# A change to a kernel

A Trainium2 kernel in Tile. Each change is traced through the code before it is run; then its result is given, and at the end why.

## The inputs

From the reference program:

~~~python
kernel_name = 'mk_conv_preact_d2_conv_nchw256_f8a961'
def setup_inputs(seed: int = 0):
    np.random.seed(seed)
    _w = jnp.asarray
    def _rec_inputs():
        import jax
        import jax.numpy as jnp
        _gk = jax.random.key(seed)
        x = -0.0002928 + 1 * jax.random.normal(jax.random.fold_in(_gk, 1), (4, 256, 64, 64), jnp.float32)
        return x
    x = _rec_inputs()
    def _L0_conv_setup():
        import jax, jax.numpy as jnp
        import numpy as np
        from jax import lax
        NUM_HEADS = 8
        HEAD_DIM = 32
        DIM = NUM_HEADS * HEAD_DIM
        SR = 2
        B, H, W = (4, 64, 64)
        key = jax.random.key(seed)
        ks = jax.random.split(key, 6)
        x = jax.random.normal(ks[0], (B, DIM, H, W), dtype=jnp.float32)
        Wq = jax.random.normal(ks[1], (DIM, DIM), dtype=jnp.float32) * (1.0 / np.sqrt(DIM))
        Wk = jax.random.normal(ks[2], (DIM, DIM, SR, SR), dtype=jnp.float32) * (1.0 / np.sqrt(DIM * SR * SR))
        Wv = jax.random.normal(ks[3], (DIM, DIM, SR, SR), dtype=jnp.float32) * (1.0 / np.sqrt(DIM * SR * SR))
        rel_h = jax.random.normal(ks[4], (1, NUM_HEADS, HEAD_DIM, 1, H // SR), dtype=jnp.float32)
        rel_w = jax.random.normal(ks[5], (1, NUM_HEADS, HEAD_DIM, W // SR, 1), dtype=jnp.float32)
        return {'x': x, 'Wq': Wq, 'Wk': Wk, 'Wv': Wv, 'rel_h': rel_h, 'rel_w': rel_w}
    _L0_conv_all = _L0_conv_setup()
    _L0_conv_in = {k: v for k, v in _L0_conv_all.items() if k in ('Wq', 'Wk', 'Wv', 'rel_h', 'rel_w', )}
    del _L0_conv_all
    def _L1_conv_setup():
        import jax, jax.numpy as jnp
        import numpy as np
        from jax import lax
        DIM = 256
        NUM_HEADS = 8
        AREA = 4
        HEAD_DIM = DIM // NUM_HEADS
        def _conv1x1(x, w, b):
            return jnp.einsum('bchw,oc->bohw', x, w) + b[None, :, None, None]
        def _dwconv7(x, w, b):
            y = lax.conv_general_dilated(x, w, window_strides=(1, 1), padding=[(3, 3), (3, 3)], dimension_numbers=('NCHW', 'OIHW', 'NCHW'), feature_group_count=x.shape[1])
            return y + b[None, :, None, None]
        key = jax.random.key(seed)
        ks = jax.random.split(key, 7)
        B, C, H, W = (4, DIM, 64, 64)
        x = jax.random.normal(ks[0], (B, C, H, W), dtype=jnp.float32)
        s = 0.02
        w_qkv = jax.random.normal(ks[1], (3 * C, C), dtype=jnp.float32) * s
        b_qkv = jnp.zeros((3 * C,), dtype=jnp.float32)
        w_pe = jax.random.normal(ks[2], (C, 1, 7, 7), dtype=jnp.float32) * s
        b_pe = jnp.zeros((C,), dtype=jnp.float32)
        w_proj = jax.random.normal(ks[3], (C, C), dtype=jnp.float32) * s
        b_proj = jnp.zeros((C,), dtype=jnp.float32)
        return {'x': x, 'w_qkv': w_qkv, 'b_qkv': b_qkv, 'w_pe': w_pe, 'b_pe': b_pe, 'w_proj': w_proj, 'b_proj': b_proj}
    _L1_conv_all = _L1_conv_setup()
    _L1_conv_in = {k: v for k, v in _L1_conv_all.items() if k in ('w_qkv', 'b_qkv', 'w_pe', 'b_pe', 'w_proj', 'b_proj', )}
    del _L1_conv_all
    return {
        "x": x,
        "L0_conv_Wq": _L0_conv_in["Wq"],
        "L0_conv_Wk": _L0_conv_in["Wk"],
        "L0_conv_Wv": _L0_conv_in["Wv"],
        "L0_conv_rel_h": _L0_conv_in["rel_h"],
        "L0_conv_rel_w": _L0_conv_in["rel_w"],
        "L1_conv_w_qkv": _L1_conv_in["w_qkv"],
        "L1_conv_b_qkv": _L1_conv_in["b_qkv"],
        "L1_conv_w_pe": _L1_conv_in["w_pe"],
        "L1_conv_b_pe": _L1_conv_in["b_pe"],
        "L1_conv_w_proj": _L1_conv_in["w_proj"],
        "L1_conv_b_proj": _L1_conv_in["b_proj"],
    }
~~~

## The kernel

This version passes the check below. Parts that the changes do not touch are left out, as marked.

~~~python
from collections import deque
from contextlib import ExitStack
import concourse.bass as bass
import concourse.tile as tile
from concourse import mybir
from concourse.masks import make_identity
from concourse._compat import with_exitstack
FP = mybir.dt.float32
I32 = mybir.dt.int32
AF = mybir.ActivationFunctionType
ALU = mybir.AluOpType
AX = mybir.AxisListType
P = 128
B, C, HH, WW = 4, 256, 64, 64
N = HH * WW
CT = C // P
NH, HD = 8, 32
NAREA = 4
TA = N // NAREA
RA = HH // NAREA
MK = 1024
NKT = MK // P
CH = 512
NCH = N // CH
RC = CH // WW
HALO = 3
# ... lines 27 to 38 stand in the diff
    ctx: ExitStack,
    tc: tile.TileContext,
    x: bass.AP,
    wq0: bass.AP,
    wk0: bass.AP,
    wv0: bass.AP,
    relh: bass.AP,
    relw: bass.AP,
    wqkv: bass.AP,
    bqkv: bass.AP,
    wpe: bass.AP,
    bpe: bass.AP,
    wproj: bass.AP,
    bproj: bass.AP,
    out: bass.AP,
    bad: bass.AP,
):
    nc = tc.nc
    V, S, G, T = nc.vector, nc.scalar, nc.gpsimd, nc.tensor
    const = ctx.enter_context(tc.tile_pool(name="const", bufs=1))
    pool = ctx.enter_context(tc.tile_pool(name="work", bufs=1))
    psum = ctx.enter_context(tc.tile_pool(name="psum", bufs=1, space=bass.MemoryType.PSUM))
    dram = ctx.enter_context(tc.tile_pool(name="dram", bufs=1, space=bass.MemoryType.DRAM))
# ... lines 62 to 76 stand in the diff
    wk0_sb = const.tile([P, CT, 4, C], FP, name="wk0_sb")
    wv0_sb = const.tile([P, CT, 4, C], FP, name="wv0_sb")
    wqkv_sb = const.tile([P, CT, 3, C], FP, name="wqkv_sb")
    wp_sb = const.tile([P, CT, C], FP, name="wp_sb")
    nc.sync.dma_start(wk0_sb, wk0.rearrange("(t p) k o -> p t k o", p=P))
    nc.sync.dma_start(wv0_sb, wv0.rearrange("(t p) k o -> p t k o", p=P))
    nc.sync.dma_start(wq0_sb, wq0.rearrange("(t p) o -> p t o", p=P))
    relh_sb = const.tile([P, CT, 32], FP, name="relh_sb")
    relw_sb = const.tile([P, CT, 32], FP, name="relw_sb")
    nc.sync.dma_start(relh_sb, relh.rearrange("(t p) j -> p t j", p=P))
# ... lines 87 to 94 stand in the diff
    nc.sync.dma_start(bpe_sb, bpe.rearrange("(t p) -> p t", p=P))
    bproj_sb = const.tile([P, CT], FP, name="bproj_sb")
    nc.sync.dma_start(bproj_sb, bproj.rearrange("(t p) -> p t", p=P))
    bpv_sb = const.tile([P, CT], FP, name="bpv_sb")
    V.tensor_add(bpv_sb, bpe_sb, bqkv_sb[:, 2, :])
    gmat = const.tile([P, P // 8, 8], FP, name="gmat")
    G.memset(gmat, 0.125)
    G.affine_select(
        out=gmat, in_=gmat, compare_op=ALU.is_ge, fill=0.0, base=0,
        pattern=[[-8, P // 8], [0, 8]], channel_multiplier=1,
    )
    G.affine_select(
        out=gmat, in_=gmat, compare_op=ALU.is_ge, fill=0.0, base=7,
        pattern=[[8, P // 8], [0, 8]], channel_multiplier=-1,
    )
    gmat = gmat.rearrange("p g e -> p (g e)")
    neghalf = const.tile([P, CT], FP, name="neghalf")
    G.memset(neghalf, -0.5)
    ones = const.tile([P, HD], FP, name="ones")
# ... lines 114 to 119 stand in the diff
            cols = slice(HD * i, HD * i + HD)
            T.matmul(out[cols, :], lhsT=lhsT[:, cols], rhs=rhs, start=start, stop=stop)
    def ps_pair(name):
        return psum.tile([P, 2, CH], FP, tag="s", name=name, bufs=3)
    plan = {}
    def at(g, j, f):
        g, j = g + int(j // NKT), int(j % NKT)
        plan.setdefault((g, j), []).append(f)
    side = deque()
# ... lines 129 to 133 left out
    def need(made, key):
        while key not in made:
            advance()
        return made[key]
    stats, norms = {}, {}
    def stats_of(key):
        if key not in stats:
            stats[key] = pool.tile([P, CT, NCH, 6], FP, tag="st", name=f"st_{key[0]}{key[1]}", bufs=2)
        return stats[key]
    def plan_norm(key, g, j):
        name = f"{key[0]}{key[1]}"
        made = {}
        def aggregate():
            for tag, cols in (("mv", 2), ("gmean", 1), ("dev", 1), ("gvar", 1)):
                shape = [P, CT, cols] if cols > 1 else [P, CT]
                made[tag] = pool.tile(shape, FP, tag=tag, name=f"{tag}_{name}", bufs=2)
            mv = made["mv"]
            for t in range(CT):
                V.bn_aggr(out=mv[:, t, :], in_=stats[key][:, t].rearrange("p c s -> p (c s)"))
        def means():
            mv, mean, dev = made["mv"], made["gmean"], made["dev"]
            ps = ps_pair(f"gm_{name}")[:, 0, :CT]
            T.matmul(ps, lhsT=gmat, rhs=mv[:, :, 0], start=True, stop=True)
            S.copy(mean, ps)
            V.tensor_sub(dev, mv[:, :, 0], mean)
            V.tensor_mul(dev, dev, dev)
            V.tensor_add(dev, dev, mv[:, :, 1])
        def variances():
# ... lines 162 to 168 stand in the diff
            G.tensor_scalar(shift, shift, -1.0, None, ALU.mult)
            norms[key] = shift, rstd
        at(g, j, aggregate)
        at(g, j + 1, means)
        at(g, j + 3, variances)
    def normalize(key, dst, src, t):
        shift, rstd = norms[key]
        S.activation(dst, src, AF.Identity, bias=shift[:, t : t + 1], scale=rstd[:, t : t + 1])
    qs, ks, vs, atts, dens, avs = {}, {}, {}, {}, {}, {}
    def k_tile(key):
        return pool.tile([P, 2, MK], FP, tag="k", name="k_" + "_".join(map(str, key)), bufs=2)
    def v_tile(key):
# ... lines 181 to 187 stand in the diff
            T.matmul(
                pairs[h // 2][:, h % 2, :], lhsT=k[rows, unit[0], j * P : (j + 1) * P], rhs=q[rows, :],
                start=True, stop=True,
            )
        for i in range(2):
            S.activation(p[i], pairs[i], AF.Exp, scale=SCALE)
        return p
    def weighted(unit, j, p, av):
        v = unit[3]()
        for h in range(4):
            T.matmul(
# ... lines 199 to 211 stand in the diff
        few = pool.tile([P, 2, CH // HD], FP, tag="few", name="few", bufs=2)
# ... lines 213 to 219 stand in the diff
            V.tensor_reduce(sums[:, 1, g : g + 1], rb, AX.X, ALU.add)
            return
        nc.sync.dma_start(rows, den_sb[0:P:HD, :])
        nc.sync.dma_start(few[:, 0, :], rows.rearrange("h (q n) -> (h q) n", n=CH // HD))
        made = {}
        def reciprocals():
            rb = made["rb"] = pool.tile([P, CH], FP, tag="rb", name="rb", bufs=1)
            recs = dram.tile([4, CH], FP, tag="recs", name=f"recs_{g}", bufs=4)
            V.reciprocal(few[:, 1, :], few[:, 0, :])
            V.tensor_reduce(sums[:, :, g], few, AX.X, ALU.add)
            nc.sync.dma_start(recs.rearrange("h (q n) -> (h q) n", n=CH // HD), few[:, 1, :])
            for h in range(4):
# ... lines 232 to 239 stand in the diff
        return atts[key]
    def plan_a(b, u, prep):
        key = ("A", b)
        areas = {}
        seen = {}
        def look(c):
            seen[c] = first[c] if b == 0 else load_chunk(b, c, "xs")
        def add_stats(c):
            for t in range(CT):
                V.bn_stats(out=stats_of(key)[:, t, c, :], in_=seen[c][:, t, :])
        taps = {}
        def load(a):
            areas[a] = [first[2 * a + half] if b == 0 else load_chunk(b, 2 * a + half, "xa") for half in range(2)]
        def make_taps(a):
            h = pool.tile([P, CT, TA], FP, tag="h", name=f"taps_{b}_{a}", bufs=3)
            taps[a] = h.rearrange("p t (u w n) -> p t u w n", u=2, w=2)
            for half, part in enumerate(areas.pop(a)):
                pixels = part.rearrange("p t (i u j w) -> p t u w i j", u=2, w=2, j=32)
                for t in range(CT):
                    for i in range(2):
                        normalize(
                            key,
                            taps[a][:, t, i, :, P * half : P * half + P].rearrange("p w (i j) -> p w i j", j=32),
                            pixels[:, t, i], t,
                        )
        def make_k(a):
            if a == 0:
                taps["k"] = k_tile(key)
            k, ps = taps["k"], ps_pair(f"k0ps_{b}_{a}")
            for qd in range(2):
                for n in range(8):
                    t, i, w = n // 4, n // 2 % 2, n % 2
                    product(
                        ps[:, qd, :256], lhsT=wk0_sb[:, t, 2 * i + w, qd * P : (qd + 1) * P],
                        rhs=taps[a][:, t, i, w], start=(n == 0), stop=(n == 7),
                    )
                    if n == 3 or n == 7 and qd == 0:
                        yield
            S.copy(k[:, :, a * 256 : (a + 1) * 256], ps[:, :, :256])
            if a == NAREA - 1:
                for qd in range(2):
                    rows = k[:, qd, :].rearrange("p (i j) -> p i j", j=32)
                    V.tensor_add(rows, rows, relh_sb[:, qd : qd + 1, :].to_broadcast([P, 32, 32]))
                    V.tensor_add(rows, rows, relw_sb[:, qd, :].unsqueeze(2).to_broadcast([P, 32, 32]))
                ks[key] = k
        def make_v(a):
            if a == 0:
                taps["v"] = v_tile(key)
            v, ps = taps["v"], ps_pair(f"v0ps_{b}_{a}")
            for m in range(2):
                for n in range(8):
                    t, i, w = n // 4, n // 2 % 2, n % 2
                    product(
                        ps[:, m, :C], lhsT=taps[a][:, t, i, w, m * P : (m + 1) * P],
                        rhs=wv0_sb[:, t, 2 * i + w, :], start=(n == 0), stop=(n == 7),
                    )
                    if n == 3 or n == 7 and m == 0:
                        yield
            S.copy(v[:, 2 * a : 2 * a + 2, :], ps[:, :, :C])
            if a == NAREA - 1:
                vs[key] = v
        for c in range(NCH):
            at(prep + c // 2, 4 * (c % 2), lambda c=c: look(c))
            at(prep + c // 2, 4 * (c % 2) + 3, lambda c=c: add_stats(c))
        plan_norm(key, prep + 4, 1)
        for a in range(NAREA):
            g = u - NAREA + a
            at(g - 1, 2, lambda a=a: load(a))
            at(g - 1, 5, lambda a=a: make_taps(a))
            at(g, 0, lambda a=a: make_k(a))
            at(g, 3, lambda a=a: make_v(a))
# ... lines 311 to 316 left out
        def make_q(c):
            hq = hqs.pop(c)
            q = pool.tile([P, 2, CH], FP, tag="q", name=f"q0_{b}_{c}", bufs=2)
            ps = ps_pair(f"q0ps_{b}_{c}")
            for qd in range(2):
# ... lines 322 to 326 left out
                if qd == 0:
                    yield
            S.copy(q, ps)
            qs["A", b, c] = q
        def load_residual(c):
            xcs[c] = load_chunk(b, c, "xc")
        def add_residual(c):
            V.tensor_add(xcs[c], xcs[c], atts["A", b, c])
        def store_chunk(c):
            xc = xcs.pop(c)
            for t in range(CT):
                V.bn_stats(out=stats_of(("B", b))[:, t, c, :], in_=xc[:, t, :])
            nc.sync.dma_start(xmid[b][c], xc)
        for c in range(NCH):
            g = u + 2 * c
            at(g - 2, 4, lambda c=c: fetch(c))
            at(g - 1, 1, lambda c=c: norm_chunk(c))
            at(g - 1, 4, lambda c=c: make_q(c))
            at(g + 2, 4, lambda c=c: load_residual(c))
            at(g + 3, 4, lambda c=c: add_residual(c))
            at(g + 3, 5, lambda c=c: store_chunk(c))
        return [
            (
                n % 2,
                lambda n=n: need(qs, ("A", b, n // 2))[:, n % 2, :],
                lambda: need(ks, key),
                lambda: need(vs, key),
                lambda n=n: att_of(("A", b, n // 2)),
# ... lines 355 to 357 left out
    def plan_b(b, u):
        key = ("B", b)
        hs = {}
        def load(a):
            hs[a] = pool.tile([P, CT, TA], FP, tag="h", name=f"h1_{b}_{a}", bufs=3)
            for half in range(2):
                nc.sync.dma_start(hs[a][:, :, half * CH : (half + 1) * CH], xmid[b][2 * a + half])
        def norm(a):
# ... lines 366 to 368 left out
        def make_k(a, qd):
            if qd == 0:
                kvs["k"] = k_tile(("B", b, a))
            k, ps = kvs["k"], ps_pair(f"k1ps_{b}_{a}_{qd}")
            for half in range(2):
# ... lines 374 to 378 left out
                if half == 0:
                    yield
            S.activation(
                k[:, qd, :].rearrange("p (h n) -> p h n", h=2), ps, AF.Identity, bias=bqkv_sb[:, 1, qd : qd + 1]
            )
            if qd == 1:
                ks["B", b, a] = k
        def make_v(a, half):
            if half == 0:
                kvs["v"] = v_tile(("B", b, a))
            v, ps = kvs["v"], ps_pair(f"v1ps_{b}_{a}_{half}").rearrange("p k (m c) -> p (k m) c", m=2)
            for m in range(4):
# ... lines 391 to 396 left out
                if m == 1:
                    yield
            S.copy(v[:, 4 * half : 4 * half + 4, :], ps)
            if half == 1:
                vs["B", b, a] = v
        def make_q(c):
            q = pool.tile([P, 2, CH], FP, tag="q", name=f"q1_{b}_{c}", bufs=2)
            ps = ps_pair(f"q1ps_{b}_{c}")
            for qd in range(2):
# ... lines 406 to 411 left out
                if qd == 0:
                    yield
            for qd in range(2):
                S.activation(q[:, qd, :], ps[:, qd, :], AF.Identity, bias=bqkv_sb[:, 0, qd : qd + 1])
            qs["B", b, c] = q
        for a in range(NAREA):
            g = u + 4 * a
            at(g - 6, 3, lambda a=a: load(a))
            at(g - 5, 2, lambda a=a: norm(a))
            for qd in range(2):
                at(g - 4, 1 + 4 * qd, lambda a=a, qd=qd: make_k(a, qd))
            for half in range(2):
                at(g - 2 - half, 1, lambda a=a, half=half: make_v(a, 1 - half))
# ... lines 425 to 440 stand in the diff
                    product(
                        ps[:, to, :], lhsT=wp_sb[:, t, to * P : (to + 1) * P], rhs=cv[:, t, :],
# ... lines 443 to 461 stand in the diff
                lambda n=n: need(qs, ("B", b, n // 2))[:, n % 2, :],
                lambda n=n: need(ks, ("B", b, n // 4)),
                lambda n=n: need(vs, ("B", b, n // 4)),
                lambda n=n: att_of(("B", b, n // 2)),
# ... lines 466 to 471 stand in the diff
            made["h"] = chunk_tile(f"hv_{b}_{c}")
            nc.sync.dma_start(made["h"], xmid[b][c])
        def norm():
# ... lines 475 to 481 stand in the diff
                    product(
                        ps[:, t, :], lhsT=wqkv_sb[:, tt, 2, t * P : (t + 1) * P], rhs=h[:, tt, :],
                        start=(tt == 0), stop=(tt == CT - 1),
                    )
# ... lines 486 to 536 stand in the diff
        u = i * UNITS
        if layer == "A":
            units += plan_a(b, u, u - UNITS)
            ends[b] = u + UNITS
# ... lines 541 to 556 stand in the diff
    def do(g, j):
        for f in plan.pop((g, j), []):
            task = f()
            if task is not None:
                side.append(task)
    for g, j in sorted(k for k in plan if k[0] < 0):
        do(g, j)
        while side:
            advance()
    engines = mybir.EngineType
# ... lines 567 to 595 stand in the diff
        g, j = divmod(now[0], NKT)
        if now[0] < last:
            if j == 0:
# ... lines 599 to 605 stand in the diff
        if before is not None:
            weighted(*before)
            if j == 0:
                avs[g - 1] = pool.tile([P, CH], FP, tag="av", name="av_sb", bufs=2)
                S.copy(avs[g - 1], before[3])
        before = None
        if now[0] < last:
            if j == 0:
                av = psum.tile([P, CH], FP, tag="av", name="av", bufs=1)
            sum_up(g, j, ps)
            before = units[g], j, ps[j], av
# ... lines 617 to 623 stand in the diff
    ps = ps_pair("count")[0:1, 0, 0:1]
    T.matmul(ps, lhsT=least, rhs=ones[:, 0:1], start=True, stop=True)
    V.tensor_scalar(bad, ps, -1.0, float(P), ALU.mult, ALU.add)
class PairUnit:
    def __init__(self, group, qd, s):
        self.group, self.qd, self.s = group, qd, s
@with_exitstack
def general_path(
    ctx: ExitStack,
    tc: tile.TileContext,
    x: bass.AP,
    wq0: bass.AP,
    wk0: bass.AP,
    wv0: bass.AP,
    relh: bass.AP,
    relw: bass.AP,
    wqkv: bass.AP,
    bqkv: bass.AP,
    wpe: bass.AP,
    bpe: bass.AP,
    wproj: bass.AP,
    bproj: bass.AP,
    out: bass.AP,
):
    nc = tc.nc
    V, S, G, T = nc.vector, nc.scalar, nc.gpsimd, nc.tensor
    const = ctx.enter_context(tc.tile_pool(name="gconst", bufs=1))
    pool = ctx.enter_context(tc.tile_pool(name="gwork", bufs=1))
    psum = ctx.enter_context(tc.tile_pool(name="gpsum", bufs=1, space=bass.MemoryType.PSUM))
    xv = x.rearrange("b (t p) n -> b p t n", p=P)
    ov = out.rearrange("b (t p) n -> b p t n", p=P)
    def load_x(b):
        tiles = []
        for a in range(NAREA):
            xt = pool.tile([P, CT, TA], FP, tag="x", name=f"x_{a}", bufs=5)
            nc.sync.dma_start(xt, xv[bass.ds(b, 1)].rearrange("o p t n -> p (o t) n")[:, :, a * TA : (a + 1) * TA])
            tiles.append(xt)
        return tiles
    wq0_sb = const.tile([P, CT, C], FP, name="wq0_sb")
    wk0_sb = const.tile([P, CT, 4, C], FP, name="wk0_sb")
    wv0_sb = const.tile([P, CT, 4, C], FP, name="wv0_sb")
    wqkv_sb = const.tile([P, CT, 3, C], FP, name="wqkv_sb")
    wp_sb = const.tile([P, CT, C], FP, name="wp_sb")
    S.dma_start(wk0_sb, wk0.rearrange("(t p) k o -> p t k o", p=P))
    S.dma_start(wv0_sb, wv0.rearrange("(t p) k o -> p t k o", p=P))
    S.dma_start(wq0_sb, wq0.rearrange("(t p) o -> p t o", p=P))
    relh_sb = const.tile([P, CT, 32], FP, name="relh_sb")
    relw_sb = const.tile([P, CT, 32], FP, name="relw_sb")
    S.dma_start(relh_sb, relh.rearrange("(t p) j -> p t j", p=P))
    S.dma_start(relw_sb, relw.rearrange("(t p) j -> p t j", p=P))
    G.dma_start(wqkv_sb, wqkv.rearrange("(t p) k o -> p t k o", p=P))
    G.dma_start(wp_sb, wproj.rearrange("(t p) o -> p t o", p=P))
    wpe_sb = const.tile([P, CT, 49], FP, name="wpe_sb")
    G.dma_start(wpe_sb, wpe.rearrange("(t p) k -> p t k", p=P))
    bqkv_sb = const.tile([P, 3, CT], FP, name="bqkv_sb")
    G.dma_start(bqkv_sb, bqkv.rearrange("k (t p) -> p k t", p=P))
    bpe_sb = const.tile([P, CT], FP, name="bpe_sb")
    G.dma_start(bpe_sb, bpe.rearrange("(t p) -> p t", p=P))
    bproj_sb = const.tile([P, CT], FP, name="bproj_sb")
    G.dma_start(bproj_sb, bproj.rearrange("(t p) -> p t", p=P))
    bv_row = const.tile([1, C], FP, name="bv_row")
    G.dma_start(bv_row, bqkv[2:3, :])
    ident = const.tile([P, P], FP, name="ident")
    make_identity(nc, ident)
    gmat = const.tile([P, P // 8, 8], FP, name="gmat")
    G.memset(gmat, 0.125)
    G.affine_select(
# ... lines 691 to 693 left out
    G.affine_select(
# ... lines 695 to 698 left out
    neghalf = const.tile([P, CT], FP, name="neghalf")
    G.memset(neghalf, -0.5)
    ones_row = const.tile([1, P], FP, name="ones_row")
    G.memset(ones_row, 1.0)
    def ps_small(name):
        return psum.tile([P, CH], FP, tag="m", name=name, bufs=1)
    def ps_wide(name):
        return psum.tile([P, 2, CH], FP, tag="s", name=name, bufs=3)
    def ps_any(name, wide):
        return ps_wide(name)[:, 0, :] if wide else ps_small(name)
    bv_bc = const.tile([P, C], FP, name="bv_bc")
    bv_ps = ps_small("bv_ps")
    T.matmul(bv_ps[:, :C], lhsT=ones_row, rhs=bv_row, start=True, stop=True)
    V.tensor_copy(bv_bc, bv_ps[:, :C])
# ... lines 713 to 717 left out
    def group_stats(st, name):
# ... lines 719 to 722 left out
        T.matmul(mean_ps[:, :CT], lhsT=gmat, rhs=mv[:, :, 0], start=True, stop=True)
# ... lines 724 to 730 left out
        T.matmul(var_ps[:, :CT], lhsT=gmat, rhs=dev, start=True, stop=True)
# ... lines 732 to 734 left out
        G.tensor_tensor(rstd, var, neghalf, ALU.pow)
        return mean, rstd
    def normed(xtiles, mean, rstd, r0, r1, name):
        h = pool.tile([P, CT, RP * WW], FP, tag="h", name=f"h_{name}", bufs=2)
        for a in range(NAREA):
            lo, hi = max(r0, a * RA), min(r1, (a + 1) * RA)
            if lo < hi:
                for t in range(CT):
                    V.tensor_scalar(
                        h[:, t, (lo - r0) * WW : (hi - r0) * WW],
                        xtiles[a][:, t, (lo - a * RA) * WW : (hi - a * RA) * WW],
                        mean[:, t : t + 1], rstd[:, t : t + 1],
                        ALU.subtract, ALU.mult,
                    )
        return h
    def pair_tiles(tag, cols, bufs, name):
        return [pool.tile([P, cols], FP, tag=tag, name=f"{name}_{s}", bufs=bufs) for s in range(2)]
    def k_tiles(name):
        tiles = pair_tiles("k", MK, 6, name)
        for kt in tiles:
            G.memset(kt[32:33, :], 1.0)
            G.memset(kt[96:97, :], 1.0)
        return tiles
    def v_tile(name):
        v = pool.tile([P, NKT, NH // 2, 3, HD], FP, tag="v", name=name, bufs=2)
        for kt in range(NKT):
            G.memset(v[:, kt, :, 1, :], 1.0)
        return v
    def by_head_pairs(ap):
        return ap.rearrange("p (g e d) -> p g e d", e=2, d=HD)
    def spread_heads(tiles, cols, ps, bias):
        for i in range(4):
            dst = tiles[i % 2][64 * (i // 2) : 64 * (i // 2) + 32, cols]
            rows = slice(32 * i, 32 * i + 32)
            if bias is None:
                (S.copy if i < 2 else V.tensor_copy)(dst, ps[rows, :])
            elif i < 2:
                S.activation(dst, ps[rows, :], AF.Identity, bias=bias[rows, :])
            else:
                V.tensor_scalar_add(dst, ps[rows, :], bias[rows, :])
    def project_heads(tiles, cols, w, h, hcols, bias, name, wide=False):
        ps = ps_any(name, wide)
        for t in range(CT):
            T.matmul(ps, lhsT=w[:, t, :], rhs=h[:, t, hcols], start=(t == 0), stop=(t == CT - 1))
        spread_heads(tiles, cols, ps, bias)
    def max_item(u, n):
        qt, half = n // 2, n % 2
# ... lines 782 to 794 left out
        V.tensor_reduce(u.nm, u.mx, AX.X, ALU.max, negate=True)
    def max_rows(u):
        ps = ps_small("nm_rows")
# ... lines 798 to 805 left out
    def probs(u, kt):
        s = ps_wide("s_exp")
        for i in range(2):
            rows = slice(64 * i, 64 * i + 33)
# ... lines 810 to 814 left out
        S.activation(p, s, AF.Exp, scale=SCALE)
# ... lines 816 to 822 left out
    def divide(u, av):
        rc = pool.tile([P, CH], FP, tag="rc", name="rc", bufs=2)
        for i in range(2):
            o = slice(64 * i + 32 * u.s, 64 * i + 32 * u.s + 32)
            d = slice(64 * i + 32 - 32 * u.s, 64 * i + 64 - 32 * u.s)
            V.reciprocal(rc[o, :], av[d, :])
            row = 32 * (u.s + 2 * i)
            V.tensor_mul(u.att[row : row + 32, u.qd, :], av[o, :], rc[o, :])
    def attend(groups, side):
        units = [PairUnit(g, g % 2, s) for g in range(len(groups)) for s in range(2)]
# ... lines 833 to 868 left out
        return pool.tile([P, CT, CH], FP, tag="att", name=name, bufs=3)
    def layer0(b, xs):
# ... lines 871 to 877 left out
        for a in range(NAREA):
            h = pool.tile([P, CT, RP * WW], FP, tag="h", name=f"h_0kv_{a}", bufs=2)
            taps = h[:, :, :TA].rearrange("p t (u w n) -> p t u w n", u=2, w=2)
# ... lines 881 to 887 left out
            for qd in range(2):
# ... lines 889 to 898 left out
                for i in range(4):
                    rows = slice(32 * i, 32 * i + 32)
                    dst = ks[qd][i % 2][64 * (i // 2) : 64 * (i // 2) + 32, a * 256 : (a + 1) * 256]
# ... lines 902 to 915 left out
        hs, qs, atts = {}, {}, {}
# ... lines 917 to 933 left out
        def finish(c):
            add_stats(st1, xs[c // 2], c // 2, c % 2)
        ngroups = 16
        groups = [
# ... lines 938 to 953 left out
    def layer1(b, xs, st):
        mean, rstd = group_stats(st, f"1")
        hs, qs, ks, vs, atts, pads, accs = {}, {}, {}, {}, {}, {}, {}
# ... lines 957 to 970 left out
        def make_k(a, qd, half, wide=False):
# ... lines 972 to 993 left out
        def make_pad(a, t):
# ... lines 995 to 998 left out
            for lo in range(r0, r1, 8):
                hi = min(lo + 8, r1)
# ... lines 1001 to 1008 left out
                at = lo - (a * RA - HALO)
# ... lines 1010 to 1014 left out
        def tap(a, n):
            dy, dx = n // 7, n % 7
            if n == 0:
                for t in range(CT):
                    accs[a, t] = pool.tile([P, TA], FP, tag=f"acc{t}", name=f"acc_{a}_{t}", bufs=1)
            src = [pads[a, t][:, dy : dy + RA, dx : dx + WW] for t in range(CT)]
            acc = [accs[a, t].rearrange("p (r w) -> p r w", w=WW) for t in range(CT)]
            w = [wpe_sb[:, t, n : n + 1] for t in range(CT)]
            if n == 0:
                V.tensor_scalar(acc[0], src[0], w[0], bpe_sb[:, 0:1], ALU.mult, ALU.add)
                S.activation(acc[1], src[1], AF.Identity, bias=bpe_sb[:, 1:2], scale=w[1])
                return
            V.scalar_tensor_tensor(acc[0], src[0], w[0], acc[0], ALU.mult, ALU.add)
            tmp = pool.tile([P, TA], FP, tag="tmp", name="tmp", bufs=2)
            S.activation(tmp.rearrange("p (r w) -> p r w", w=WW), src[1], AF.Copy, scale=w[1])
            G.tensor_tensor(accs[a, 1], accs[a, 1], tmp, ALU.add)
# ... lines 1031 to 1034 left out
        def finish(a, half):
            cols = slice(half * CH, (half + 1) * CH)
            for t in range(CT):
                acc = accs[a, t][:, cols]
                G.tensor_tensor(acc, acc, atts[2 * a + half][:, t, :], ALU.add)
            o = att_tile(f"o_{a}_{half}")
            for to in range(CT):
                ps = ps_small(f"ops_{a}_{half}_{to}")
                for t in range(CT):
                    T.matmul(
                        ps, lhsT=wp_sb[:, t, to * P : (to + 1) * P], rhs=accs[a, t][:, cols],
                        start=(t == 0), stop=(t == CT - 1),
                    )
                V.scalar_tensor_tensor(
                    o[:, to, :], ps, bproj_sb[:, to : to + 1], xs[a][:, to, cols], ALU.add, ALU.add
                )
            nc.sync.dma_start(
                ov[bass.ds(b, 1)].rearrange("o p t n -> p (o t) n")[:, :, a * TA + half * CH : a * TA + (half + 1) * CH], o
            )
        ngroups = 16
        groups = [
# ... lines 1056 to 1082 left out
        for half in range(2):
# ... lines 1084 to 1088 left out
        for half in range(2):
            finish(NAREA - 1, half)
    with tc.For_i(0, B, 1) as b:
        xs = load_x(b)
        layer1(b, xs, layer0(b, xs))
def two_attention_layers(tc: tile.TileContext, *args: bass.AP):
    nc = tc.nc
    with tc.tile_pool(name="verdict", bufs=1) as pool:
# ... lines 1097 to 1135 left out
~~~

## The check

Each version is built for the chip and then run in the instruction-level simulator with its race detector on. The run must end, and the outputs must be finite and agree with the reference within bounds. A version can fail by a data race, a semaphore race, a deadlock, NaN or inf, wrong values, a read of memory that it has not written, or a refusal by the build. The simulator fills memory that was never written with NaN and refuses most reads of bytes that still belong to an earlier tile. Tile gives a tile its slot at its first write; tiles of one tag take their slots in the order in which the code first writes them, while other ready work may be reordered; a deadlock over slots is found when the kernel is built.

## Change 1, to the kernel above

~~~diff
--- before.py
+++ after.py
@@ -27,12 +27,15 @@
 RH = HH // 2
 PW = WW + 2 * HALO
 RP = RA + 2 * HALO
+XP = WW + 8
+BAND = HH // 2 + 2 * HALO
+TC = 8
 NTAP = 49
 EPS = 1e-5
 SCALE = HD ** -0.5
 MAX_STEPS = [[0, 1], [2, 3], [4], [5], [6], [7], [], []]
 LIMIT = 1e25
-BLOCKS = [("A", 0), ("A", 1), ("A", 2), ("B", 0), ("A", 3), ("B", 1), ("B", 2), ("B", 3)]
+BLOCKS = [("A", b) for b in range(B)] + [("B", b) for b in range(B)]
 UNITS = 2 * NCH
 @with_exitstack
 def direct_path(
@@ -62,15 +65,17 @@
     xv = x.rearrange("b (t p) n -> b p t n", p=P)
     ov = out.rearrange("b (t p) n -> b p t n", p=P)
     xmid = [[dram.tile([P, CT, CH], FP, name=f"xmid_{b}_{c}") for c in range(NCH)] for b in range(B)]
-    vals = [[dram.tile([P, CT, CH], FP, name=f"vals_{b}_{c}") for c in range(NCH)] for b in range(B)]
-    conv = [[dram.tile([P, CT, CH], FP, name=f"conv_{b}_{c}") for c in range(NCH)] for b in range(B)]
+    attd = [[dram.tile([P, CT, CH], FP, name=f"attd_{b}_{c}") for c in range(NCH)] for b in range(B - 1)]
+    vals = dram.tile([HH + 2 * HALO, C, B, XP], FP, name="vals")
+    conv = dram.tile([C, B, N], FP, name="conv")
+    bands = dram.tile([C // TC, 9, 2 * BAND - 7, TC], FP, name="bands")
     def chunk_tile(name):
         return pool.tile([P, CT, CH], FP, tag="chunk", name=name, bufs=6)
     def load_chunk(b, c, name):
         xc = chunk_tile(f"{name}_{b}_{c}")
         nc.sync.dma_start(xc, xv[b][:, :, c * CH : (c + 1) * CH])
         return xc
-    first = [pool.tile([P, CT, CH], FP, tag="p", name=f"first_{c}", bufs=13) for c in range(NCH)]
+    first = [pool.tile([P, CT, CH], FP, tag="p", name=f"first_{c}", bufs=10) for c in range(NCH)]
     for c in range(NCH):
         nc.sync.dma_start(first[c], xv[0][:, :, c * CH : (c + 1) * CH])
     wq0_sb = const.tile([P, CT, C], FP, name="wq0_sb")
@@ -87,8 +92,6 @@
     nc.sync.dma_start(relw_sb, relw.rearrange("(t p) j -> p t j", p=P))
     nc.sync.dma_start(wqkv_sb, wqkv.rearrange("(t p) k o -> p t k o", p=P))
     nc.sync.dma_start(wp_sb, wproj.rearrange("(t p) o -> p t o", p=P))
-    wpe_sb = const.tile([P, CT, NTAP], FP, name="wpe_sb")
-    nc.sync.dma_start(wpe_sb, wpe.rearrange("(t p) k -> p t k", p=P))
     bqkv_sb = const.tile([P, 3, CT], FP, name="bqkv_sb")
     nc.sync.dma_start(bqkv_sb, bqkv.rearrange("k (t p) -> p k t", p=P))
     bpe_sb = const.tile([P, CT], FP, name="bpe_sb")
@@ -114,6 +117,9 @@
     G.memset(ones, 1.0)
     eps = const.tile([P, 1], FP, name="eps")
     G.memset(eps, EPS)
+    vouts = [const.tile([P, CT, RC, XP], FP, name=f"vout_{n}") for n in range(2)]
+    for vout in vouts:
+        G.memset(vout, 0.0)
     sums = const.tile([P, 2, len(BLOCKS) * UNITS], FP, name="sums")
     def product(out, lhsT, rhs, start, stop):
         for i in range(4):
@@ -162,7 +168,7 @@
             ps = ps_pair(f"gv_{name}")[:, 0, :CT]
             T.matmul(ps, lhsT=gmat, rhs=made["dev"], start=True, stop=True)
             S.activation(made["gvar"], ps, AF.Identity, bias=eps)
-            norm = pool.tile([P, 2, CT], FP, tag="norm", name=f"norm_{name}", bufs=5)
+            norm = pool.tile([P, 2, CT], FP, tag="norm", name=f"norm_{name}", bufs=8)
             shift, rstd = norm[:, 0, :], norm[:, 1, :]
             G.tensor_tensor(rstd, made["gvar"], neghalf, ALU.pow)
             G.tensor_tensor(shift, made["gmean"], rstd, ALU.mult)
@@ -181,7 +187,7 @@
         return pool.tile([P, NKT, C], FP, tag="v", name="v_" + "_".join(map(str, key)), bufs=2)
     def scores(unit, j):
         q, k = unit[1](), unit[2]()
-        p = [pool.tile([P, 2, CH], FP, tag="p", name="p", bufs=13) for _ in range(2)]
+        p = [pool.tile([P, 2, CH], FP, tag="p", name="p", bufs=10) for _ in range(2)]
         pairs = [ps_pair("s"), ps_pair("s")]
         for h in range(4):
             rows = slice(HD * h, HD * h + HD)
@@ -199,13 +205,11 @@
                 av[HD * h : HD * h + HD, :], lhsT=v[:, j, unit[0] * P + HD * h : unit[0] * P + HD * h + HD],
                 rhs=p[h // 2][:, h % 2, :], start=(j == 0), stop=(j == NKT - 1),
             )
-    def divisors(g, p, q, first, last):
-        if first:
-            dens[g] = psum.tile([P, CH], FP, tag="den", name="den", bufs=1)
+    def divisors(g, p):
+        dens[g] = psum.tile([P, CH], FP, tag="den", name="den", bufs=1)
         for h in range(4):
             T.matmul(
-                dens[g][HD * h : HD * h + HD, :], lhsT=ones,
-                rhs=(p[0], q[1])[h // 2][:, h % 2, :], start=first, stop=last,
+                dens[g][HD * h : HD * h + HD, :], lhsT=ones, rhs=p[h // 2][:, h % 2, :], start=True, stop=True,
             )
     def divide(g, unit):
         den_sb = pool.tile([P, CH], FP, tag="den", name="den_sb", bufs=1)
@@ -213,7 +217,7 @@
         rows = dram.tile([4, CH], FP, tag="rows", name=f"rows_{g}", bufs=4)
         S.copy(den_sb, dens.pop(g))
         if g == len(units) - 1:
-            rb = pool.tile([P, CH], FP, tag="p", name="rb", bufs=13)
+            rb = pool.tile([P, CH], FP, tag="p", name="rb", bufs=10)
             V.reciprocal(rb, den_sb)
             V.tensor_mul(unit[4]()[:, unit[0], :], avs.pop(g), rb)
             V.tensor_reduce(sums[:, 0, g : g + 1], den_sb, AX.X, ALU.add)
@@ -232,8 +236,8 @@
                 nc.sync.dma_start(rb[HD * h : HD * h + HD, :], recs[h : h + 1, :].to_broadcast([HD, CH]))
         def multiply():
             V.tensor_mul(unit[4]()[:, unit[0], :], avs.pop(g), made["rb"])
-        at(g + 1, 7, reciprocals)
-        at(g + 2, 3, multiply)
+        at(g + 1, 5, reciprocals)
+        at(g + 2, 1, multiply)
     def att_of(key):
         if key not in atts:
             atts[key] = pool.tile([P, CT, CH], FP, tag="att", name="att_" + "_".join(map(str, key)), bufs=1)
@@ -425,16 +429,23 @@
         for c in range(NCH):
             at(u + 2 * c - 1, 4, lambda c=c: make_q(c))
         rest = {}
+        def store_att(c):
+            nc.sync.dma_start(attd[b][c], atts.pop(("B", b, c)))
         def load_rest(c):
             cv = chunk_tile(f"cv_{b}_{c}")
-            xm = chunk_tile(f"xm_{b}_{c}")
-            nc.sync.dma_start(cv, conv[b][c])
-            nc.sync.dma_start(xm, xmid[b][c])
-            rest[c] = cv, xm
+            nc.sync.dma_start(cv, conv[:, b, c * CH : (c + 1) * CH].rearrange("(t p) n -> p t n", p=P))
+            if ("B", b, c) in atts:
+                att = atts["B", b, c]
+            else:
+                att = chunk_tile(f"at_{b}_{c}")
+                nc.sync.dma_start(att, attd[b][c])
+            rest[c] = cv, att
         def add_conv(c):
-            V.tensor_add(rest[c][0], rest[c][0], atts["B", b, c])
+            cv, att = rest[c]
+            for t in range(CT):
+                V.scalar_tensor_tensor(cv[:, t, :], cv[:, t, :], bpv_sb[:, t : t + 1], att[:, t, :], ALU.add, ALU.add)
         def project(c):
-            cv, xm = rest[c]
+            cv = rest.pop(c)[0]
             ps = ps_pair(f"ops_{b}_{c}")
             for to in range(CT):
                 for t in range(CT):
@@ -443,19 +454,23 @@
                         start=(t == 0), stop=(t == CT - 1),
                     )
                 if to == 0:
+                    xm = chunk_tile(f"xm_{b}_{c}")
+                    nc.sync.dma_start(xm, xmid[b][c])
                     yield
             for to in range(CT):
                 S.activation(cv[:, to, :], ps[:, to, :], AF.Identity, bias=bproj_sb[:, to : to + 1])
-            soon(1, lambda: finish(c))
-        def finish(c):
-            cv, xm = rest.pop(c)
+            soon(1, lambda: finish(c, cv, xm))
+        def finish(c, cv, xm):
             V.tensor_add(xm, xm, cv)
             nc.sync.dma_start(ov[b][:, :, c * CH : (c + 1) * CH], xm)
         for c in range(NCH):
-            g = u + 2 * c
-            at(g + 3, 2, lambda c=c: load_rest(c))
-            at(g + 3, 4, lambda c=c: add_conv(c))
-            at(g + 3, 6, lambda c=c: project(c))
+            g, j = u + 2 * c + 3, 2
+            if b < B - 1:
+                at(g, j + 1, lambda c=c: store_att(c))
+                g, j = 0, int(NKT * (late + spread * (b * NCH + c)))
+            at(g, j, lambda c=c: load_rest(c))
+            at(g, j + 4, lambda c=c: add_conv(c))
+            at(g, j + 5, lambda c=c: project(c))
         return [
             (
                 n % 2,
@@ -466,6 +481,27 @@
             )
             for n in range(UNITS)
         ]
+    def plan_zeros(g):
+        def zeros():
+            zero = pool.tile([P, 8 * B * XP], FP, tag="rows", name="zero", bufs=2)
+            V.memset(zero, 0.0)
+            for row in (0, HALO + HH):
+                nc.sync.dma_start(
+                    vals[row : row + HALO].rearrange("r c b x -> (r c b x)").rearrange("(p n) -> p n", n=8 * B * XP),
+                    zero[: HALO * C // 8],
+                )
+            flat = bands.rearrange("k x i c -> (k x i c)").rearrange("(p n) -> p n", n=8 * B * XP)
+            nc.sync.dma_start(flat, zero[: flat.shape[0]])
+        def taps():
+            tap = pool.tile([NTAP, C], FP, tag="cout", name="tap", bufs=2)
+            nc.sync.dma_start(tap, wpe.rearrange("c k -> k c"))
+            for n in range(7):
+                nc.sync.dma_start(
+                    bands[:, :7, BAND - 1 - n, :].rearrange("k x c -> x k c"),
+                    tap[7 * n : 7 * n + 7, :].rearrange("x (k c) -> x k c", c=TC),
+                )
+        at(g, 0, zeros)
+        at(g, 2, taps)
     def plan_values(b, c, start):
         made = {}
         def load():
@@ -475,7 +511,7 @@
             for t in range(CT):
                 normalize(("B", b), made["h"][:, t, :], made["h"][:, t, :], t)
         def values():
-            h = made.pop("h")
+            h, vout = made.pop("h"), vouts[c % 2]
             ps = ps_pair(f"vals_ps_{b}_{c}")
             for t in range(CT):
                 for tt in range(CT):
@@ -486,51 +522,70 @@
                 if t == 0:
                     yield
             for t in range(CT):
-                S.activation(h[:, t, :], ps[:, t, :], AF.Identity, bias=bqkv_sb[:, 2, t : t + 1])
-            nc.sync.dma_start(vals[b][c], h)
+                S.activation(
+                    vout[:, t, :, HALO : HALO + WW], ps[:, t, :].rearrange("p (r w) -> p r w", w=WW), AF.Identity,
+                    bias=bqkv_sb[:, 2, t : t + 1],
+                )
+            for r in range(RC):
+                nc.sync.dma_start(
+                    vals[HALO + HH - 1 - c * RC - r, :, b, :].rearrange("(t p) x -> p t x", p=P), vout[:, :, r, :]
+                )
         when = int(start * NKT)
         at(0, when, load)
         at(0, when + 5, norm)
         at(0, when + 7, values)
-    def plan_conv(b, half, t, start, pace):
+    band_tiles = {}
+    def plan_conv(n, start):
         made = {}
-        row = half * RH
-        top, bottom = max(0, row - HALO), min(HH, row + RH + HALO)
         def load():
-            made["v"] = pool.tile([P, RH + HALO, WW], FP, tag="vin", name=f"vin_{b}_{half}_{t}", bufs=2)
-            for c in range(top // RC, (bottom - 1) // RC + 1):
-                lo, hi = max(top, c * RC), min(bottom, (c + 1) * RC)
+            row, size = C * B * XP, 4 * B * XP
+            made["x"] = xs = pool.tile([3 * BAND, 2, 4, B, XP], FP, tag="rows", name=f"rows_{n}", bufs=2)
+            for half in range(2):
+                for s in range(3):
+                    nc.sync.dma_start(
+                        xs[s * BAND : (s + 1) * BAND, half].rearrange("p c b x -> p (c b x)")[:, : size - s],
+                        bass.AP(
+                            tensor=vals.tensor, offset=vals.offset + (1 - half) * (HH // 2) * row + n * size + s,
+                            ap=[[row, BAND], [1, size - s]],
+                        ),
+                    )
+            k, part = divmod(4 * n, TC)
+            if part == 0:
+                band = band_tiles[k] = pool.tile([3 * BAND, 3, HH // 2, TC], FP, tag="band", name=f"band_{k}", bufs=2)
+                step = (2 * BAND - 7) * TC
+                for s in range(3):
+                    nc.sync.dma_start(
+                        band[s * BAND : (s + 1) * BAND].rearrange("p g y c -> p g (y c)"),
+                        bass.AP(
+                            tensor=bands.tensor, offset=bands.offset + (9 * k + s) * step,
+                            ap=[[TC, BAND], [3 * step, 3], [1, HH // 2 * TC]],
+                        ),
+                    )
+        def convolve():
+            xs, (k, part) = made.pop("x"), divmod(4 * n, TC)
+            ps = ps_pair(f"conv_ps_{n}")[:, 0, :].rearrange("p (i b x) -> p i b x", i=2, b=B)
+            for i in range(2):
+                for g in range(3):
+                    for m in range(4):
+                        c = 2 * (m // 2) + i
+                        T.matmul(
+                            ps[HD * m : HD * m + HD, i], lhsT=band_tiles[k][:, g, :, part + c],
+                            rhs=xs[:, m % 2, c, :, 3 * g : 3 * g + WW], start=(g == 0), stop=(g == 2),
+                        )
+                if i == 0:
+                    yield
+            out = pool.tile([P, 2 * B, WW], FP, tag="cout", name=f"cout_{n}", bufs=2)
+            S.copy(out, ps.rearrange("p i b x -> p (i b) x"))
+            for ch in range(2):
                 nc.sync.dma_start(
-                    made["v"][:, lo - top : hi - top, :],
-                    vals[b][c][:, t, (lo - c * RC) * WW : (hi - c * RC) * WW].rearrange("p (r w) -> p r w", w=WW),
+                    conv[4 * n + 2 * ch : 4 * n + 2 * ch + 2].rearrange("i b (y x) -> y (i b) x", x=WW),
+                    out[HH * ch : HH * (ch + 1)],
                 )
-        def tap(dy, dx):
-            y0, y1 = max(0, -dy - row), min(RH, HH - dy - row)
-            x0, x1 = max(0, -dx), min(WW, WW - dx)
-            up = row + dy - top
-            src = made["v"][:, y0 + up : y1 + up, x0 + dx : x1 + dx]
-            n = (dy + HALO) * 7 + dx + HALO
-            w = wpe_sb[:, t, n : n + 1]
-            if dy == 0 and dx == 0:
-                made["acc"] = pool.tile([P, RH, WW], FP, tag="acc", name=f"acc_{b}_{half}_{t}", bufs=1)
-                V.tensor_scalar(made["acc"], src, w, bpv_sb[:, t : t + 1], ALU.mult, ALU.add)
-            else:
-                dst = made["acc"][:, y0:y1, x0:x1]
-                V.scalar_tensor_tensor(dst, src, w, dst, ALU.mult, ALU.add)
-        def store():
-            for c in range(RH // RC):
-                nc.sync.dma_start(
-                    conv[b][half * (RH // RC) + c][:, t, :],
-                    made["acc"][:, c * RC : (c + 1) * RC, :].rearrange("p r w -> p (r w)"),
-                )
-        when = lambda units: int((start + units) * NKT)
-        at(0, when(-0.6), load)
-        taps = [(0, 0)] + [
-            (dy, dx) for dy in range(-HALO, HALO + 1) for dx in range(-HALO, HALO + 1) if dy or dx
-        ]
-        for n, (dy, dx) in enumerate(taps):
-            at(0, when((pace - 0.6) * n / NTAP), lambda dy=dy, dx=dx: tap(dy, dx))
-        at(0, when(pace - 0.6), store)
+        when = int(start * NKT)
+        at(0, when, load)
+        at(0, when + 8, convolve)
+    begin, pace = 70.5, 0.6
+    late, spread = begin + pace * (C // 4) + 1.5, 0.6
     units = []
     ends = {}
     for i, (layer, b) in enumerate(BLOCKS):
@@ -541,16 +596,12 @@
             plan_norm(("B", b), u + UNITS + 1, 7)
         else:
             units += plan_b(b, u)
-    begin, pace = 22.3, 6.3
-    start = begin
+    plan_zeros(2)
     for b in range(B):
-        assert start >= ends[b] + 6.0
         for c in range(NCH):
-            plan_values(b, c, start - (7.5 - 1.2 * c if b else 3.7 - 0.4 * c) if c < 5 else start + 3.0 * (c - 4))
-        for half in range(2):
-            for t in range(CT):
-                plan_conv(b, half, t, start, pace)
-                start += pace
+            plan_values(b, c, ends[b] + 2.0 + (0.4 if b == B - 1 else 1.5) * c)
+    for n in range(C // 4):
+        plan_conv(n, begin + pace * n)
     later, now = {}, [0]
     def soon(steps, f):
         later.setdefault(now[0] + steps, []).append(f)
@@ -567,29 +618,13 @@
     ctx.enter_context(
         tc.manual_schedule(engines={engines.PE, engines.Activation, engines.DVE, engines.Pool, engines.SP})
     )
-    def free(g):
-        return g + 1 < begin or g > start
     def sum_up(g, j, ps):
-        add = lambda i, to, j: soon(1, lambda: V.tensor_add(ps[to][i], ps[to][i], ps[j][i]))
-        fold = lambda to, j: G.dma_start(ps[to][0], ps[j][0], accum_op=ALU.add)
-        if free(g):
+        for i in range(2):
             if j:
-                add(0, 0, j)
-                add(1, 0, j)
-            groups = [(9, 0, 0)]
-        else:
-            if j % 2:
-                fold(j - 1, j)
-            if j == 3:
-                soon(3, lambda: fold(0, 2))
-            if j % 3:
-                add(1, j - j % 3, j)
-            groups = [(9, 0, 0), (10, 4, 3), (11, 6, 6)]
+                soon(1, lambda i=i: V.tensor_add(ps[0][i], ps[0][i], ps[j][i]))
         if j == NKT - 1:
-            for n, (step, p, q) in enumerate(groups):
-                last = n == len(groups) - 1
-                soon(step - j, lambda n=n, p=p, q=q, last=last: divisors(g, ps[p], ps[q], n == 0, last))
-            soon(step - j, lambda: divide(g, units[g]))
+            soon(2, lambda: divisors(g, ps[0]))
+            soon(2, lambda: divide(g, units[g]))
     before = None
     last = len(units) * NKT
     while now[0] < last or plan or later or side:
@@ -599,7 +634,7 @@
                 ps = {}
             ps[j] = scores(units[g], j)
         do(g, j)
-        rooms = (0, 2, 4, 5, 7) if free(g) else (0, 4, 5, 6, 7)
+        rooms = (0, 2, 3, 4, 5, 6, 7) if begin < g < late else (0, 2, 4, 5, 7)
         for _ in range((j in rooms or len(side) > 2) + (len(side) > 4)):
             if side:
                 advance()
@@ -617,7 +652,7 @@
         for f in later.pop(now[0], []):
             f()
         now[0] += 1
-    within = pool.tile([P, 2 * len(units)], FP, tag="p", name="within", bufs=13)
+    within = pool.tile([P, 2 * len(units)], FP, tag="p", name="within", bufs=10)
     V.tensor_scalar(within, sums.rearrange("p k g -> p (k g)"), LIMIT, None, ALU.is_le)
     least = pool.tile([P, 1], FP, tag="least", name="least", bufs=1)
     V.tensor_reduce(least, within, AX.X, ALU.min)
~~~

### Trace

1. Hunks in order.
- Constants XP=72, BAND=38, TC=8; BLOCKS becomes A0..A3, B0..B3.
- DRAM: attd, vals [70,256,4,72], conv [256,4,4096], bands [32,9,69,8]; tag "p" 13→10.
- wpe_sb removed; vouts added, zeroed; norm bufs 8.
- divisors becomes one start/stop group; reciprocals/multiply earlier.
- plan_b: store_att, att reload, bias add, xm loaded inside project, late schedule.
- plan_zeros (tags "rows", "cout"); values writes vout, stores flipped rows.
- plan_conv becomes PE matmuls (tags "rows", "band", "cout", PSUM "s").
- sum_up on VectorE only; rooms.

2. Zeros. zero is [128,2304]. vals pad: 3·256·4·72 = 221184 = 96·2304, and HALO·C/8 = 96 partitions. Rows 0..2 and 67..69 are covered. bands: 32·9·69·8 = 158976 = 69·2304, exact. taps writes `bands[:, :7, 37-n, :]`, so x = 7, 8 stay zero. Sizes agree.

3. Tap load. `nc.sync.dma_start(tap, wpe.rearrange("c k -> k c"))`: wpe was read as "(t p) k", so it is [256,49]. The view [49,256] has last-dim step 49 elements. The Trainium skill, "DMA: Bandwidth & Descriptors", states that such a pattern lowers to one descriptor per element and advises rearranging. 49 partitions give k = 7 engines, 12544/7 = 1792 descriptors each, far below 65,535. Whether dma_start refuses a non-contiguous last dim the Trainium skill does not say; existing loads such as `bpe.rearrange("(t p) -> p t")` are also strided. Open risk of refusal.

4. vals coverage. Row index 66 − 8c − r: c=0,r=0 gives 66, c=7,r=7 gives 3. All b, all channels, all 72 columns come from vout, whose pads were memset. Every element is written. A3 ends at unit 64; its norm lands at g=81−16=65 step 7 plus 3, that is (66,2). values for b=3: load at unit 66.0, norm at step 528+5 = (66,5), after norms is set. The last chunk starts at 68.8, values at step 557, before conv load at 564.

5. xs load. row = 73728, size = 1152 = 4 channels. half 0 starts at vals row 32, reads 32..69; half 1 reads 0..37. In bounds. Partition block s is filled only over `[:, : size - s]`, so for s=1 element 1151, for s=2 elements 1150 and 1151 stay unwritten: c=3, b=3, x=70,71. The matmul reads `3*g : 3*g+WW`, at most x=69. Not read. The source end for n=63, row 69: 63·1152 + s + size − s, exactly the tensor end.

6. Values. Partition (s,p), half 0: vals row 32+p is image row 34−p. band[(s,p),g,y,c] = bands[k, s+3g, p+y, c], p+y ≤ 68 in range; last offset (279+2+6)·552 + 37·8 + 255 = 158975. Nonzero at p+y = 37−n, weight index 7n+x, n the kernel row. Image row = 34−(37−n−y) = y+n−3. Correct for y in 0..31. Half 1: vals row p is image row 66−p = 32+y+n−3, output row 32+y. Column: padded x+3g+s = x+kx, image column x+kx−3. kx=7,8 multiply zeros against finite data (next b's pad, written). Output partitions 32m: m=2ch+half, channel 2ch+i, so `out[64ch:64ch+64]` is y 0..63, stored to conv channels 4n+2ch+i. Matches.

7. Bias. conv input already holds the v bias, and bpv_sb = bpe + bv is added in add_conv where the old centre tap added it. Same sum.

8. Conv matmul legality. K=114, M=32, N=256, output at partitions 0/32/64/96, lhsT column step 8. All start at partition 0, one row tile. i=0 finishes its three g before i=1 sets start in the same bank and quadrant; that clears bits only, data remain. Safe. The merge "i b" over conv has step 4·4096 = B·N, mergeable.

9. Timing. late = 70.5+38.4+1.5 = 110.4. Last conv: load at step int(108.3·8)=866, convolve 874; first load_rest at 883. Convolve is a side generator; rooms give 7 advances a unit plus extras, so the store is traced by 883 with likelihood; advance is left out.

10. B blocks. B0 at u=64: load(0) at g=58, norm long set. B3 at u=112 loads xmid[3] from 106. B3's load_rest at (115+2c,2): multiply of unit g+1 is at (g+3,1), before. att_of is called in multiply of unit g at (g+2,1), so atts holds the key; used at (g+3,6).

11. Tag "att", bufs=1. Chunk c occupies units g, g+1; writes at (g+2,1), (g+3,1). Next chunk's first write is at (g+4,1). Readers: A add_residual (g+3,4); B store_att (g+3,3); B3 add_conv (g+3,6). All precede. For b<3, the latest pop is b=2,c=7 at (113,3); its late load is at 110.4+0.6·23=124.2. b=0..2 always find the key popped: b=2,c=0 load at 120. Closed. Multiply at (g+2,1) needs divide: scheduled at j=7 plus 2 → (g+1,1), which plans (g+1,5). Fine. The add for j=7 runs at (g+1,0), before divisors.

12. Tag "p", bufs=10. `first` holds 8 until taps; area 3 taps at (−2,5), before scores start. In the loop ps[0] (2 tiles) lives until (g+1,1); ps[j] lives one step. Peak at (g+1,1): old ps0, new ps0, ps1, plus ps7 just freed: 8 at most. Fits.

13. Tag "chunk", bufs=6, in units 110–131. Late stream every 4.8 steps: cv lives from load through project (+5, generator, +1 finish), about 8 steps; at 4 steps; xm about 3. Peak about two cv, one at, one xm = 4. B3 stream every 16 steps adds cv and xm: 6. Is a seventh first write possible while project waits in side? rooms after late are 5 of 8, with make_k/v/q generators also queued; project needs two advances. Late load at step L, project queued L+5, next load L+4.8, third load L+9.6 takes two tiles. If the first finish comes after L+9.6, live: cv1, xm1, cv2, (xm2), cv3, at3, with at2 freed at L+8.8: 5–6, plus B3's cv up to 2: 7–8. The blocked DMA sits on SP under manual_schedule. Releases need xm1's store, a later SP instruction, and cv1's read by the later V add. If at3's load blocks SP, cv1 is still released by V.tensor_add, which needs xm1 (loaded earlier) and S activation after PE work, which may depend on later SP DMAs, such as for divide's rb on VectorE. Side demand: 1.67 projects·2 + B generators about 2.5 a unit ≈ 6 against 5 rooms plus overflow extras, so the queue sits near 3 entries and delays are real. Slot deadlock is possible, not shown.

14. "rows" and "band", bufs=2: load every 4.8 steps, convolve 8 steps later plus queue. Tile n+2 is first written at L+9.6 and needs convolve n done; PE does not depend on that blocked DMA except through later q/k loads and the divide chain: den_sb (bufs 1) needs `rows` DMA on SP, traced after. A delayed convolve behind a blocked SP could cycle with divisors only if delayed over a unit. Possible, unlikely.

15. SBUF. Removed: p 12 KiB, vin 17.5, acc 8, wpe 0.4 = 37.9 KiB. Added: rows 18432, band 6144, cout 4096, vouts 9216 = 37888 B = 37 KiB. Net slightly lower.

16. Weighing. No certain fault was found. Possible ones in order: refusal of the transposed tap DMA, a slot cycle on "chunk" or "rows". The riskiest new access is the partly filled xs, closed by `3 * g : 3 * g + WW` ending at x=69. A pass is forecast, with moderate confidence.

Verdict before the run: it passes the check (chance of passing: 57 in 100).

### Result

The version passed the check.

## Why change 1 passed

A near version deadlocked:

~~~text
DeadlockException: Deadlock detected!
Tile at_1_1_26916 (needed by I-26917, InstDMACopy from kernel.py::443) is waiting for a slot of tag 'chunk' of pool 'work' (bufs=6); all of that tag's slots are held by cv_1_0_26766, cv_1_1_26912, cv_3_0_26802, xm_1_0_26767, xm_1_1_26913, xm_3_0_26803.
Tile p_27106 (needed by I-27114, InstActivation from kernel.py::199) is waiting for a slot of tag 'p' (without tag= or offset=, a tile's tag is its name) of pool 'work' (bufs=10); all of that tag's slots are held by p_26952, p_26953, p_26980, p_26981, p_27017, p_27018, p_27046, p_27047, p_27078, p_27079.
[cut]
~~~

From that version to this one:

~~~diff
--- before.py
+++ after.py
@@ -434,7 +434,5 @@
         def load_rest(c):
             cv = chunk_tile(f"cv_{b}_{c}")
-            xm = chunk_tile(f"xm_{b}_{c}")
             nc.sync.dma_start(cv, conv[:, b, c * CH : (c + 1) * CH].rearrange("(t p) n -> p t n", p=P))
-            nc.sync.dma_start(xm, xmid[b][c])
             if ("B", b, c) in atts:
                 att = atts["B", b, c]
@@ -442,11 +440,11 @@
                 att = chunk_tile(f"at_{b}_{c}")
                 nc.sync.dma_start(att, attd[b][c])
-            rest[c] = cv, xm, att
+            rest[c] = cv, att
         def add_conv(c):
-            cv, xm, att = rest[c]
+            cv, att = rest[c]
             for t in range(CT):
                 V.scalar_tensor_tensor(cv[:, t, :], cv[:, t, :], bpv_sb[:, t : t + 1], att[:, t, :], ALU.add, ALU.add)
         def project(c):
-            cv, xm, _ = rest[c]
+            cv = rest.pop(c)[0]
             ps = ps_pair(f"ops_{b}_{c}")
             for to in range(CT):
@@ -457,10 +455,11 @@
                     )
                 if to == 0:
+                    xm = chunk_tile(f"xm_{b}_{c}")
+                    nc.sync.dma_start(xm, xmid[b][c])
                     yield
             for to in range(CT):
                 S.activation(cv[:, to, :], ps[:, to, :], AF.Identity, bias=bproj_sb[:, to : to + 1])
-            soon(1, lambda: finish(c))
-        def finish(c):
-            cv, xm, _ = rest.pop(c)
+            soon(1, lambda: finish(c, cv, xm))
+        def finish(c, cv, xm):
             V.tensor_add(xm, xm, cv)
             nc.sync.dma_start(ov[b][:, :, c * CH : (c + 1) * CH], xm)
~~~

The tightest place is tag "chunk" (bufs=6) from `late` = 110.4 on, where the tails of b=0..2 arrive every 4.8 steps and B3's tail every 16. The rule comes from the message: a tile waits for a slot while all six are held, and a cycle over slots fails the build.

In the near version `load_rest` first wrote cv, xm and att together, and xm stayed until `finish`. The message shows the count: cv_1_0, xm_1_0, cv_1_1, xm_1_1, cv_3_0, xm_3_0 hold six slots and at_1_1 is the seventh. By the schedule, load_rest(3,0) is at step 922 and load_rest(1,0), (1,1) at 921 and 926. The message is cut; likely, under `manual_schedule`, the blocked at_1_1 load held back the later `nc.sync` stores that free the xm tiles, and also add_conv(1,1) at step 930, behind which VectorE's later adds wait; the wait of p_27106 would follow from that. The cv tiles are freed by `V.tensor_add(xm, xm, cv)` in `finish`, whose step depends on the unprinted `advance`.

This version writes `xm = chunk_tile(f"xm_{b}_{c}")` inside `project`, at `j + 5` or later. `add_conv` at `j + 4` comes first, so a chunk's att is read before its xm is written, and a chunk needs two slots, not three. At step 926 the holders are cv_1_0, cv_3_0, cv_1_1, at_1_1 and at most xm_1_0: five, since project(3,0) is planned at 927 and the message lists no tile of chunk (0,7), whose project is planned at 921. The near version gave no program; this version on a chip is not run.

The trace in hindsight. Step 13 found the deciding place and credited the short life of xm, but left it open; steps 13 and 14 guessed at queue delays, and step 9 rested on the left-out `advance`.
Step 4: the value 65 is right; it comes from `u + UNITS + 1` = 48+16+1.
Step 6: "next b's pad" is false; the column read is at most 63+6+2 = 71, inside the same b's row of 72.
Step 14: "load every 4.8 steps" holds for "rows" only; a band tile is loaded under `if part == 0`, every second n.
Step 12: "area 3 taps at (−2,5), before scores start" leaves A0's `fetch` unprinted.
Step 13: "B generators about 2.5 a unit" is a guess.
The result settles, for build and simulator only: the strided tap DMA is accepted, no slot cycle forms on "chunk", "rows", "band" or "p", SBUF fits, and the unwritten xs tail raises no fault.

To carry over. When a schedule change makes two streams draw on one pool tag under `manual_schedule`, count the tiles of that tag held at the step where the streams overlap, from first write to last use, against bufs. Check whether the instruction that frees a slot stands behind the waiting write on the same queue.
